# A change to a kernel

A Trainium2 kernel in Tile. Each change is traced through the code before it is run; then its result is given, and at the end why.

## The inputs

The reference program's inputs, by name, type and shape:

~~~text
x: float32 [2, 256, 256]
ctx_1024: float32 [2, 4096, 256]
mask_BxS2_bk0: bool [2, 4096]
mask_BxS2_ik0: int32 [2, 4096]
L0_xattn_Wq: float32 [256, 256]
L0_xattn_bq: float32 [256]
L0_xattn_Wk: float32 [256, 256]
L0_xattn_bk: float32 [256]
L0_xattn_Wv: float32 [256, 256]
L0_xattn_bv: float32 [256]
L0_xattn_Wo: float32 [256, 256]
L0_xattn_bo: float32 [256]
L0_attn_scale1: float32 [256]
L0_attn_scale2: float32 [256]
L0_attn_gamma: float32 [256]
L0_attn_qkv_w: float32 [768, 256]
L0_attn_proj_w: float32 [256, 256]
L0_attn_proj_b: float32 [256]
L0_attn_conv1_w: float32 [512, 256]
L0_attn_conv1_b: float32 [512]
L0_attn_conv2_w: float32 [256, 512]
L0_attn_conv2_b: float32 [256]
L0_ffn_w1_w: float32 [1024, 256]
L0_ffn_w1_s: float32 [1024]
L0_ffn_w2_w: float32 [1024, 256]
L0_ffn_w2_s: float32 [1024]
L0_ffn_h1_w: float32 [1024, 1024]
L0_ffn_h1_s: float32 [1024]
L0_ffn_h2_w: float32 [1024, 1024]
L0_ffn_h2_s: float32 [1024]
L0_ffn_w3_w: float32 [256, 1024]
L0_ffn_w3_s: float32 [256]
L1_xattn_Wq: float32 [256, 256]
L1_xattn_bq: float32 [256]
L1_xattn_Wk: float32 [256, 256]
L1_xattn_bk: float32 [256]
L1_xattn_Wv: float32 [256, 256]
L1_xattn_bv: float32 [256]
L1_attn_Wq: float32 [256, 256]
L1_attn_Wk: float32 [256, 256]
L1_attn_Wv: float32 [256, 256]
L1_attn_gamma: float32 [1]
L1_ffn_gate_w: float32 [8, 256]
L1_ffn_w_gate: float32 [8, 128, 256]
L1_ffn_w_up: float32 [8, 128, 256]
L1_ffn_w_down: float32 [8, 256, 128]
L2_xattn_Wq: float32 [256, 256]
L2_xattn_bq: float32 [256]
L2_xattn_Wk: float32 [256, 256]
L2_xattn_bk: float32 [256]
L2_xattn_Wv: float32 [256, 256]
L2_xattn_bv: float32 [256]
L2_attn_W_k: float32 [256, 256]
L2_attn_W_v: float32 [256, 256]
L2_attn_W_o: float32 [256, 256]
L2_ffn_router_w: float32 [256, 8]
L2_ffn_router_b: float32 [8]
L2_ffn_routed_w1: float32 [8, 256, 128]
L2_ffn_routed_w3: float32 [8, 256, 128]
L2_ffn_routed_w2: float32 [8, 128, 256]
L2_ffn_shared_w1: float32 [2, 256, 128]
L2_ffn_shared_w3: float32 [2, 256, 128]
L2_ffn_shared_w2: float32 [2, 128, 256]
L3_xattn_q_w: float32 [256, 256]
L3_xattn_q_b: float32 [256]
L3_xattn_k_w: float32 [256, 256]
L3_xattn_k_b: float32 [256]
L3_xattn_v_w: float32 [256, 256]
L3_xattn_v_b: float32 [256]
L3_attn_Wq: float32 [256, 256]
L3_attn_Wk: float32 [256, 256]
L3_attn_Wv: float32 [512, 256]
L3_attn_Wg: float32 [512, 256]
L3_attn_Wo: float32 [256, 512]
L3_attn_gnorm_w: float32 [128]
L3_ffn_wq: float32 [256, 256]
L3_ffn_bq: float32 [256]
L3_ffn_wk: float32 [256, 256]
L3_ffn_bk: float32 [256]
L3_ffn_wv: float32 [256, 256]
L3_ffn_bv: float32 [256]
L3_ffn_wo: float32 [256, 256]
L3_ffn_bo: float32 [256]
L3_ffn_ln1_g: float32 [256]
L3_ffn_ln1_b: float32 [256]
L3_ffn_ln2_g: float32 [256]
L3_ffn_ln2_b: float32 [256]
L3_ffn_wr: float32 [256, 8]
L3_ffn_w1: float32 [8, 256, 1024]
L3_ffn_b1: float32 [8, 1024]
L3_ffn_w2: float32 [8, 1024, 256]
L3_ffn_b2: float32 [8, 256]
~~~

## The kernel

This version passes the check below. Parts that the changes do not touch are left out, as marked.

~~~python
# ... lines 1 to 4 stand in the diff
import concourse.tile as tile
from concourse import mybir
from concourse.bass_utils import run_bass_kernel_spmd
F32 = mybir.dt.float32
F32R = mybir.dt.float32r
BF16 = mybir.dt.bfloat16
U8 = mybir.dt.uint8
I32 = mybir.dt.int32
AF = mybir.ActivationFunctionType
ALU = mybir.AluOpType
AX = mybir.AxisListType
PSUM = bass.MemoryType.PSUM
DRAM = bass.MemoryType.DRAM
P = 128
B, S, D, L = 2, 256, 256, 4096
NTOK = B * S
NT = NTOK // P
QT = S // P
HEADS, HD = 16, 16
# ... lines 24 to 29 left out
STACK = 6 * HD
# ... lines 31 to 123 left out
    for i, parts in enumerate(SLOTS):
        at = 0
        for name, r, n, _ in parts:
# ... lines 127 to 176 left out
    eye = np.eye(P, dtype=np.float32)
    tri = (p[:, None] <= p[None, :]).astype(np.float32)
    diag = (p[:, None] // HD == p[None, :] // HD).astype(np.float32)
    slot = np.broadcast_to(p.astype(np.float32), (P, P))
    first = np.broadcast_to(8.0 - np.arange(8, dtype=np.float32), (P, 8))
    half = np.where(p[:, None, None] // HD + 8 * np.arange(2)[None, :, None] == np.arange(HEADS)[None, None, :], -0.5, 0.0)
# ... lines 183 to 201 left out
    at, places = 0, {}
# ... lines 203 to 206 left out
COL_AT, NCOL = _places([(n, k) for n, k, _ in COLS])
ROW_AT, NROW = _places([(n, k) for n, k, _ in ROWS])
CONST_AT, NCONST = _places([(n, c.shape[1]) for n, c in _consts()])
def host_arrays(a):
    w = np.zeros((len(SLOTS), P, SLOT), np.float32)
    for i, parts in enumerate(SLOTS):
        at = 0
        for _, r, n, layout in parts:
            w[i, :, at : at + r * n] = layout(a).reshape(P, r * n)
            at += r * n
    cols = np.zeros((P, NCOL), np.float32)
# ... lines 218 to 220 left out
    ctx = a["ctx_1024"].reshape(B * L, D)
    return {
# ... lines 223 to 227 left out
        "w": w,
        "cols": cols,
# ... lines 230 to 235 stand in the diff
    def __getitem__(self, k):
        return Pair(self.h[k], self.l[k])
    def rearrange(self, *a, **k):
        return Pair(self.h.rearrange(*a, **k), self.l.rearrange(*a, **k))
    def to_broadcast(self, shape):
        return Pair(self.h.to_broadcast(shape), self.l.to_broadcast(shape))
class Weight:
    def __init__(self, k, name):
        self.k, self.name = k, name
        self.slot, self.at, self.r, self.n = PART_AT[name]
        self.got = {}
    def __call__(self, c, lo=0, hi=None):
        a, b = c * self.n + lo, c * self.n + (self.n if hi is None else hi)
        i = a // 512
        assert (b - 1) // 512 == i
        if i not in self.got:
            self.got[i] = self.k.load_weight(self.slot, self.at + i * 512)
        return self.got[i][:, a - i * 512 : b - i * 512]
# ... lines 254 to 267 stand in the diff
    def __init__(self, ctx, tc, ins, out):
        self.tc, self.nc, self.ins, self.out = tc, tc.nc, ins, out
        self.n = 0
        pool = lambda name, **k: ctx.enter_context(tc.tile_pool(name=name, **k))
        self.pools = {c: pool(c, bufs=n) for c, (_, n) in CLASSES.items()}
        self.fix = pool("fix", bufs=1)
# ... lines 274 to 280 stand in the diff
    def t(self, pool, shape, tag, dt=F32, **k):
        self.n += 1
        return pool.tile(shape, dt, tag=tag, name=f"{tag}_{self.n}", **k)
    def tile(self, cls, shape, dt=F32):
        assert int(np.prod(shape[1:])) * SIZE[dt] <= CLASSES[cls][0], (cls, shape)
        return self.t(self.pools[cls], shape, cls, dt)
    def small(self, shape, tag, dt=F32, **k):
        return self.t(self.sm, shape, tag, dt, **k)
    def pair(self, cls, n=512):
        t = self.tile(cls, [P, 2, n], F32R)
        return Pair(t[:, 0, :], t[:, 1, :])
    def psum(self, cls="mm"):
        return self.t(self.ps[cls], [P, 512], cls)
    def psum2(self, cls="mm"):
        return self.psum(cls).rearrange("p (t d) -> p t d", t=2)
    def weight(self, name):
        if name not in self.wts:
            self.wts[name] = Weight(self, name)
        return self.wts[name]
    def load_weight(self, slot, at):
        raw = self.tile("raw", [P, 512])
# ... lines 302 to 306 left out
        at = COL_AT[name][0] + i
        return self.cols[:, at : at + n]
    def col_pair(self, name, i=0, n=1):
        at = COL_AT[name][0] + i
        return self.colp[:, at : at + n]
    def row(self, name, at=0, n=None):
        a, size = ROW_AT[name]
        n = n or size
        r = self.tile("t2", [P, n]) if n > 256 else self.t(self.rowp, [P, n], "row")
        load = self.nc.sync.dma_start(r, self.ins["rows"][0:1, a + at : a + at + n].to_broadcast([P, n]))
# ... lines 317 to 323 left out
        load = self.nc.sync.dma_start(c, self.ins["consts"][:, a + at : a + at + n])
# ... lines 325 to 327 left out
    def after(self, inst, gate=None):
        gate = gate or self.gate
        self.tc.add_manual_dep(inst.ins, gate.ins.name, mybir.DependencyInfo(mybir.DependencyClass.Sync, mybir.DependencyReason.DATA), reason="not before its stage")
    def copy(self, out, in_):
        self.flip ^= 1
        if self.flip:
            self.nc.vector.tensor_copy(out, in_)
        else:
            self.nc.scalar.copy(out, in_)
    def split(self, dst, src, low=None):
        self.nc.scalar.copy(dst.h, src)
        (low or self.nc.gpsimd).tensor_tensor(dst.l, src, f32(dst.h), ALU.subtract)
    def split_v(self, dst, src):
        self.nc.vector.tensor_copy(dst.h, src)
        self.nc.gpsimd.tensor_tensor(dst.l, src, f32(dst.h), ALU.subtract)
    def split_ps(self, dst, ps, bias=None, scale=None):
        nc = self.nc
        if bias is not None:
            nc.scalar.activation(dst.h, ps, AF.Identity, bias=bias)
            nc.vector.scalar_tensor_tensor(dst.l, ps, bias, f32(dst.h), ALU.add, ALU.subtract)
        elif scale is not None:
            nc.scalar.activation(dst.h, ps, AF.Identity, scale=scale)
            nc.vector.scalar_tensor_tensor(dst.l, ps, scale, f32(dst.h), ALU.mult, ALU.subtract)
# ... lines 351 to 358 stand in the diff
    def chain(self, ps, terms):
        for i, (a, b) in enumerate(terms):
            self.mm3(ps, a, b, i == 0, i == len(terms) - 1)
    def proj_t(self, ps, w, xT, m):
        self.chain(ps, [(w(c, m * P, (m + 1) * P), x) for c, x in enumerate(xT)])
    def proj(self, ps, xT, t, w, lo=0, hi=None):
        self.chain(ps, [(x[:, t * P : (t + 1) * P], w(c, lo, hi)) for c, x in enumerate(xT)])
    def proj_both(self, xT, w):
        ps = self.psum2()
        for t in range(QT):
            self.proj(ps[:, t, :], xT, t, w)
        return ps
# ... lines 371 to 383 left out
        xn = self.tile("t2", [P, QT, D])
# ... lines 385 to 402 left out
                u = self.tile("t2", [P, 2, S])
# ... lines 404 to 413 left out
    def proj_t_all(self, w, xT, bias=None, scale=None):
        out = self.pair("t4").rearrange("p (c n) -> p c n", c=2)
        ps = self.psum2()
# ... lines 417 to 429 left out
        xb = self.tile("t2", [P, QT, D])
        self.nc.gpsimd.tensor_tensor(xb, x, self.both(row), ALU.add)
        return xb
    def context_t(self, at):
        out = []
        for c in range(2):
            raw = self.tile("raw", [P, 512])
            self.nc.sync.dma_start(raw, self.ins["ctxT"][c * P : (c + 1) * P, at : at + 512])
            out.append(self.pair("ctx"))
            self.split(out[c], raw)
        return out
    def x_queries(self, b, pre, scale):
        nc = self.nc
        xnT = self.normed_t(self.x[b])
        qT = self.proj_t_all(self.weight(f"{pre}.wq"), xnT, bias=f"{pre}.bq")
        qk = self.proj_t_all(self.weight(f"{pre}.wk"), qT, scale=scale)
        ps = self.psum()
        self.chain(ps[0:1, :S], [(self.col_pair(f"{pre}.bk", c), qT[c]) for c in range(2)])
        qrow = self.tile("t2", [1, S])
        nc.vector.tensor_scalar(qrow, ps[0:1, :S], scale, None, ALU.mult)
        ps = self.psum()
# ... lines 451 to 455 left out
    def x_scores(self, b, queries, masked=False):
# ... lines 457 to 460 left out
        for k in range(8):
            at = b * L + k * 512
            cT = self.context_t(at)
            if masked:
# ... lines 465 to 475 stand in the diff
                    nc.vector.reduce_max(mx[:, q, k : k + 1], part, axis=AX.X)
                else:
                    nc.vector.tensor_scalar(part, ps, qb[:, q : q + 1], LEAST, ALU.add, ALU.max, accum_out=mx[:, q, k : k + 1])
        return s, mx
    def x_exp(self, scores):
        nc = self.nc
# ... lines 482 to 517 stand in the diff
        for t in range(QT):
            self.nc.vector.scalar_tensor_tensor(y[:, t, :], ps[:, t, :], ri[:, t : t + 1], xb[:, t, :], ALU.mult, ALU.add)
        self.x[b] = y
    def x_plain_out(self, b, pre, oT, ri):
        xb = self.add_row(self.x[b], self.row(f"{pre}.bv"))
        self.scaled_plus(b, self.proj_both(oT, self.weight(f"{pre}.wv")), ri, xb)
    def x0_bias(self):
        ps = self.psum()
# ... lines 526 to 530 left out
        xb = self.add_row(self.x[b], self.bo)
        cT = self.proj_t_all(self.weight("x0.wv"), oT)
# ... lines 533 to 536 left out
        xr = self.tile("t2", [P, QT, D])
# ... lines 538 to 543 left out
        return self.transposed(self.tiles(xr), scale=scale)
    def a0(self, b):
        nc = self.nc
        wq, wkv, proj = (self.weight(f"a0.{n}") for n in ("q", "kv", "proj"))
# ... lines 548 to 552 left out
        ps = self.psum2()
        for m in range(2):
            self.proj_t(ps[:, m, :], wq, xrT, m)
        sq = self.tile("t2", [P, 2, S])
        nc.scalar.activation(sq, ps, AF.Square)
        qT = self.tile("t2", [P, 2, S])
        nc.scalar.activation(qT, sq, AF.Exp, scale=-0.5)
        kx = self.tile("t2", [P, QT, D])
        v = self.tile("t2", [P, QT, 2, P])
# ... lines 562 to 564 left out
            sq = self.tile("t2", [P, 256])
# ... lines 566 to 568 left out
        kv = self.tile("t2", [P, 2, 256])
# ... lines 570 to 579 left out
        o = self.tile("t2", [P, QT, D])
# ... lines 581 to 594 left out
        oT = self.transposed(self.tiles(o))
        ps = self.proj_both(oT, proj)
        y = self.tile("t2", [P, QT, D])
        u = self.tile("t2", [P, QT, D])
# ... lines 599 to 602 left out
        hT = []
# ... lines 604 to 608 left out
            g = self.tile("t2", [P, S])
# ... lines 610 to 612 left out
        base = self.tile("t2", [P, QT, D])
        nc.gpsimd.tensor_tensor(base, x, y, ALU.add)
        ps = self.proj_both(hT, conv2)
        u = self.tile("t2", [P, QT, D])
# ... lines 617 to 620 left out
    def f0_in(self, b, h):
        nc = self.nc
        w1, w2 = self.weight("f0.w1"), self.weight("f0.w2")
        xnT = self.normed_t(self.x[b])
        for m in range(8):
# ... lines 626 to 628 left out
            g = self.tile("t2", [P, 2, S])
            nc.scalar.activation(g[:, 0, :], ps[:, 0, :], AF.Silu, scale=self.col("f0.w1", m))
            nc.vector.scalar_tensor_tensor(g[:, 1, :], ps[:, 1, :], self.col("f0.w2", m), g[:, 0, :], ALU.mult, ALU.mult)
# ... lines 632 to 638 stand in the diff
            w = self.weight(f"f0.{name}.{i}")
            pss = [self.psum() for m in range(2)]
            for c in range(8):
                for m in range(2):
                    self.mm3(pss[m], w(c, m * P, (m + 1) * P), h[c], c == 0, c == 7)
# ... lines 644 to 650 stand in the diff
    def f0_out(self, b, h):
        nc = self.nc
        ps = self.proj_both([x[:, b * S : (b + 1) * S] for x in h], self.weight("f0.w3"))
        u = self.tile("t2", [P, QT, D])
# ... lines 655 to 658 left out
    def a1(self, b):
# ... lines 660 to 662 left out
        xnT = self.transposed(self.tiles(xn))
# ... lines 664 to 667 left out
        base = self.tile("t2", [P, QT, D])
        nc.gpsimd.tensor_tensor(base, self.x[b], xn, ALU.add)
        ps = self.psum2()
        for t in range(QT):
            self.chain(ps[:, t, :], [(gT[c][:, t * P : (t + 1) * P], fT[c]) for c in range(2)])
        nm = self.small([P, QT], "nm2")
        nc.vector.tensor_reduce(nm, ps, axis=AX.X, op=ALU.max, negate=True)
        p = self.tile("t2", [P, QT, S])
        su = self.small([P, QT], "su2")
# ... lines 677 to 680 left out
        pT = self.transposed(self.tiles(p))
        ps = self.psum2()
# ... lines 683 to 685 left out
        u = self.tile("t2", [P, QT, D])
# ... lines 687 to 690 left out
    def logits(self, xT, gate, bias=None):
        nc = self.nc
        ps = self.psum()
        self.chain(ps[:8, :S], [(self.col_pair(gate, 8 * c, 8), xT[c]) for c in range(2)])
        lgT = self.tile("t2", [8, S])
        nc.scalar.copy(lgT, ps[:8, :S])
        ps = self.psum()[:, : QT * 8].rearrange("p (t e) -> p t e", t=QT)
# ... lines 698 to 711 left out
        nc.vector.reduce_max(mx, v, axis=AX.X)
        at = self.small([P, n, 8], "fm_at")
# ... lines 714 to 716 left out
        nc.vector.reduce_max(most, at, axis=AX.X)
# ... lines 718 to 728 left out
        xnT = self.normed_t(self.x[b])
# ... lines 730 to 737 left out
        wg, wu = self.weight("f1.wg"), self.weight("f1.wu")
        hs = [self.tile("big", [P, 8 * P]) for t in range(QT)]
# ... lines 740 to 744 left out
                g = self.tile("t2", [P, 512])
# ... lines 746 to 752 left out
        ps = self.psum2()
# ... lines 754 to 761 left out
    def thirds(self, parts, v, tmp):
        nc = self.nc
        nc.scalar.copy(parts[0], v)
        nc.vector.tensor_tensor(tmp, v, parts[0], ALU.subtract)
# ... lines 766 to 772 stand in the diff
        return dst
    def stack(self, rows, cls):
        halves = [self.tile(cls, [rows, HEADS // 2, S], BF16) for i in range(2)]
        for x in halves:
            self.after(self.nc.gpsimd.memset(x[STACK:rows, :, :], 1.0))
        return halves
    def fill(self, halves, src, order):
        for n, x in enumerate(halves):
            for i, c in enumerate(order):
                part = src[c, n * P : (n + 1) * P, :].rearrange("(h r) t -> r h t", r=HD)
# ... lines 783 to 786 left out
    def mh_queries(self, w, xT, bias, tag, cls):
        nc = self.nc
        ps = self.psum2()
        q = self.tile("t2", [P, 2, S])
        for m in range(2):
            self.proj_t(ps[:, m, :], w, xT, m)
            nc.vector.tensor_scalar(q[:, m, :], ps[:, m, :], self.col(bias, m), 0.25, ALU.add, ALU.mult)
        src = self.parts_out(q, tag)
        qs = self.stack(STACK + 4, cls)
        for x in qs:
# ... lines 797 to 823 stand in the diff
        nc.vector.tensor_tensor(tmp, nm, parts[:, 0, :], ALU.subtract)
        nc.vector.tensor_copy(parts[:, 1, :], tmp)
        nc.vector.tensor_tensor(parts[:, 2, :], tmp, parts[:, 1, :], ALU.subtract)
        for jj in range(2):
            ps = self.psum("tp")
            for i in range(4):
# ... lines 830 to 836 stand in the diff
        n = nk // P
        query = self.head(qs)
        for k in range(n):
            p = self.tile(cls, [P, 4, S])
            for hp in range(2):
                ps = self.psum2()
# ... lines 843 to 849 stand in the diff
                    lhsT=v(k, j),
                    rhs=p[:, j, :],
# ... lines 852 to 862 stand in the diff
        ri = self.small([P, QT, 4], "mh_ri")
        nc.vector.reciprocal(ri, ps4[:, :, :, HD])
        nc.vector.tensor_mul(
            o[:, :, g * 64 : (g + 1) * 64].rearrange("p t (j d) -> p t j d", j=4),
            ps4[:, :, :, :HD],
            ri.unsqueeze(3).to_broadcast([P, QT, 4, HD]),
        )
    def a2_merged(self):
        nc = self.nc
        wk, wv = self.weight("a2.wkT"), self.weight("a2.wv")
        u = self.tile("t2", [P, 2, P])
# ... lines 874 to 879 left out
    def a2(self, b):
        nc = self.nc
        wk, wo = self.weight("a2.wkT"), self.weight("a2.wo")
        rows = STACK + 6
        xnT = self.normed_t(self.x[b])
        ps = self.psum2()
        for m in range(2):
            self.proj_t(ps[:, m, :], wk, xnT, m)
        q = self.tile("t2", [P, 2, S])
        nc.vector.tensor_copy(q, ps)
        sq = self.tile("t2", [P, 2, S])
        nc.scalar.activation(sq, ps, AF.Square)
        src = self.parts_out(q, f"qd2{b}")
        ps = self.psum()
        for m in range(2):
# ... lines 895 to 901 stand in the diff
        ks, qs = self.stack(rows, "big"), self.stack(rows, "big")
        self.fill(ks, src, KEY_PARTS)
        self.fill(qs, src, QUERY_PARTS)
# ... lines 905 to 907 left out
        v = self.tile("t2", [P, QT, HEADS, HD + 1])
        self.after(nc.gpsimd.memset(v[:, :, :, HD], 1.0))
        ps = self.proj_both(xnT, wk)
        for t in range(QT):
            self.copy(v[:, t, :, :HD], ps[:, t, :].rearrange("p (h d) -> p h d", d=HD))
        o = self.tile("t2", [P, QT, D])
# ... lines 914 to 920 stand in the diff
        for c in range(2):
            self.mm3(ps[:, c, :], self.bd[:, c, :], oT[c])
        self.split_ps(mT, ps)
# ... lines 924 to 926 left out
    def f2_gates(self, b):
        nc = self.nc
        xnT = self.normed_t(self.x[b])
# ... lines 930 to 942 left out
        h2 = self.small([P, QT, 8], "gh")
# ... lines 944 to 949 left out
        hs = [self.tile("big", [P, 8 * P]) for t in range(QT)]
        shared = self.tile("t2", [P, QT, 2 * P])
# ... lines 952 to 956 left out
                g = self.tile("t2", [P, 512])
# ... lines 958 to 964 left out
            g = self.tile("t2", [P, 256])
# ... lines 966 to 968 left out
    def f2_down(self, b, hs, shared):
        w2, s2 = self.weight("f2.w2"), self.weight("f2.s2")
        hT = self.transposed(hs, 8, "big") + self.transposed(self.tiles(shared), 2, "big")
        self.down(b, hT, [w2(e) for e in range(8)] + [s2(e) for e in range(2)])
    def kv_setup(self):
# ... lines 974 to 980 stand in the diff
        nc.gpsimd.memset(mf, 1.0)
# ... lines 982 to 1060 stand in the diff
        gw = gn.unsqueeze(1).to_broadcast([P, 4, P])
        xnT = self.normed_t(self.x[b])
        turn = self.const("turn", self.tile("t2", [P, 2 * S])).rearrange("p (i n) -> p i n", i=2)
        qT = self.tile("t2", [P, 2, S])
        kT = self.tile("t4", [P, 2, 2, S])
        self.after(nc.gpsimd.memset(kT[64:, 0, :, :], 0.0))
        self.after(nc.gpsimd.memset(kT[:64, 1, :, :], 0.0))
        for i, n in enumerate("qk"):
            ps = [self.psum2(), self.psum2()]
            for j, w in enumerate((f"a3.w{n}", f"a3.w{n}s")):
                for m in range(2):
                    self.proj_t(ps[j][:, m, :], self.weight(w), xnT, m)
            u, w = self.tile("t2", [P, 2, S]), self.tile("t2", [P, 2, S])
            nc.vector.tensor_mul(u, ps[0], self.both(turn[:, 0, :]))
            nc.vector.tensor_mul(w, ps[1], self.both(turn[:, 1, :]))
            if i == 0:
                nc.gpsimd.tensor_tensor(qT, u, w, ALU.add)
            else:
                nc.gpsimd.tensor_tensor(kT[:64, 0, :, :], u[:64], w[:64], ALU.add)
                nc.vector.tensor_tensor(kT[64:, 1, :, :], u[64:], w[64:], ALU.add)
        v, gg = self.tile("big", [P, QT, 512]), self.tile("big", [P, QT, 512])
        for i in range(QT):
            ps = self.psum()
            self.proj(ps, xnT, i, self.weight("a3.wv"))
            nc.vector.tensor_copy(v[:, i, :], ps)
            ps = self.psum()
            self.proj(ps, xnT, i, self.weight("a3.wg"))
            nc.scalar.activation(gg[:, i, :], ps, AF.Silu)
            g4 = gg[:, i, :].rearrange("p (h n) -> p h n", h=4)
            nc.gpsimd.tensor_tensor(g4, g4, gw, ALU.mult)
        on = self.tile("big", [P, QT, 512])
        aT = []
        for h in range(4):
            decay = self.const("decay", self.tile("t2", [P, 512]), 512 * h, 512).rearrange("p (t n) -> p t n", t=2)
            c = h // 2
            ps = self.psum2()
            for t in range(QT):
                nc.tensor.matmul(ps[:, t, :], lhsT=kT[:, h % 2, c, t * P : (t + 1) * P], rhs=qT[:, c, :], start=True, stop=True)
            aT.append(self.tile("t2", [P, 2, S]))
            nc.vector.tensor_mul(aT[h], ps, decay)
        for t in range(QT):
# ... lines 1102 to 1105 left out
            sq = self.tile("t2", [P, 4, P])
# ... lines 1107 to 1112 left out
            u = self.tile("t2", [P, 4, P])
            nc.vector.tensor_mul(u, ps, rs.unsqueeze(2).to_broadcast([P, 4, P]))
            nc.gpsimd.tensor_tensor(on[:, t, :], u.rearrange("p h n -> p (h n)"), gg[:, t, :], ALU.mult)
        onT = self.transposed(self.tiles(on), 4)
        y = self.new_x(b)
        nc.vector.tensor_add(y, self.proj_both(onT, self.weight("a3.wo")), self.x[b])
        self.x[b] = y
    def f3_attn(self, b):
        nc = self.nc
        rows = STACK + 3
        wk, wv, wo = (self.weight(f"f3.{n}") for n in ("wk", "wv", "wo"))
        xn = self.layernorm(self.x[b])
        hT = self.transposed(self.tiles(self.layernorm(xn)), scale="f3.g1", bias="f3.c1")
        qs = self.mh_queries(self.weight("f3.wq"), hT, "f3.bq", f"qdf{b}", "big")
        kk = self.tile("t2", [P, 2, S])
        ps = self.psum2()
        for m in range(2):
            self.proj_t(ps[:, m, :], wk, hT, m)
            nc.vector.tensor_scalar(kk[:, m, :], ps[:, m, :], self.col("f3.bk", m), None, ALU.add)
        src = self.parts_out(kk, f"kdf{b}")
        ks = self.stack(rows, "big")
        self.fill(ks, src, KEY_PARTS)
        bv = self.row("f3.bv").rearrange("p (h d) -> p h d", d=HD)
        v = self.tile("t2", [P, QT, HEADS, HD + 1])
        self.after(nc.gpsimd.memset(v[:, :, :, HD], 1.0))
        ps = self.proj_both(hT, wv)
        for t in range(QT):
            nc.vector.tensor_add(v[:, t, :, :HD], ps[:, t, :].rearrange("p (h d) -> p h d", d=HD), bv)
        o = self.tile("t2", [P, QT, D])
# ... lines 1142 to 1151 stand in the diff
        nc.vector.tensor_add(y, self.proj_both(oT, wo), xb)
        base = self.new_x(b)
        nc.gpsimd.tensor_tensor(base, self.x[b], y, ALU.add)
        h2 = self.layernorm(y)
        nc.vector.tensor_mul(h2, h2, self.both(self.row("f3.g2")))
        nc.gpsimd.tensor_tensor(h2, h2, self.both(self.row("f3.c2")), ALU.add)
        return h2, base
    def moe(self, h2s, base):
# ... lines 1160 to 1162 left out
        for b in range(B):
            hT = self.transposed(self.tiles(h2s[b]))
# ... lines 1165 to 1167 left out
        nc.vector.reduce_max(mx, lg, axis=AX.X)
# ... lines 1169 to 1171 left out
        su = sm("r_su", 1)
        nc.vector.reduce_sum(su, pr, axis=AX.X)
# ... lines 1174 to 1176 left out
        _, hot1 = self.first_max(pr, "a")
        _, hot2 = self.first_max(self.without(lg, hot1), "b")
        nc.vector.tensor_copy(m[:, :, :8], hot1)
        nc.vector.tensor_copy(m[:, :, 8:], hot2)
        ps = self.psum()
# ... lines 1182 to 1204 left out
        gate, gk = sm("r_gate"), sm("r_gk")
# ... lines 1206 to 1212 left out
        self.gate = nc.vector.tensor_scalar(place, place, -1.0, None, ALU.add)
# ... lines 1214 to 1218 left out
        pm = []
        gT = [self.pair("big") for e in range(8)]
        for i in range(NT):
            pm.append(self.tile("ctx", [P, 8, cap], F32R))
            gm = self.tile("t4", [P, 8, cap])
# ... lines 1224 to 1232 left out
        for half in range(2):
# ... lines 1234 to 1243 left out
        for e in range(8):
# ... lines 1245 to 1251 left out
                h = self.tile("t2", [P, 512])
# ... lines 1253 to 1260 left out
            ps = self.psum("acc")
            self.chain(ps[:, :D], [(hT[f], w2(f)) for f in range(8)])
            u = self.tile("t2", [P, D])
# ... lines 1264 to 1270 stand in the diff
        for b in range(B):
            ps = self.psum2()
# ... lines 1273 to 1275 left out
            o = self.tile("t2", [P, QT, D])
# ... lines 1277 to 1280 left out
        self.eye = self.const("eye")
# ... lines 1282 to 1286 left out
        self.cols = self.t(self.fix, [P, NCOL], "cols")
# ... lines 1288 to 1299 left out
        self.ones = one.to_broadcast([P, P])
        self.first, self.diag = self.const("first"), self.const("diag")
        self.half = self.const("half").rearrange("p (m h) -> p m h", m=2)
# ... lines 1303 to 1307 left out
    def x_layer(self, pre, scale, masked, out, then, between=None):
# ... lines 1309 to 1311 left out
        for b in range(B):
            e, ri = self.x_exp(s[b])
            oT = self.x_values(b, e)
# ... lines 1315 to 1317 left out
    def run(self):
        self.setup()
        self.kv_setup()
        self.x_layer("x0", 1.0 / 16.0, True, self.x0_out_first, self.a0)
        self.a0(1)
# ... lines 1323 to 1331 stand in the diff
        self.a1(1)
        g = [self.f1_gates(b) for b in range(B)]
# ... lines 1334 to 1351 stand in the diff
            self.x0_bias()
        self.x0_out(b, oT, ri)
def kernel(**inputs):
    arrays = host_arrays({k: np.asarray(v) for k, v in inputs.items()})
    nc = bacc.Bacc("TRN2", target_bir_lowering=False, num_devices=1)
    ins = {n: nc.dram_tensor(f"in_{n}", a.shape, mybir.dt.from_np(a.dtype), kind="ExternalInput").ap() for n, a in arrays.items()}
# ... lines 1358 to 1362 left out
~~~

## The check

Each version is built for the chip and then run in the instruction-level simulator with its race detector on. The run must end, and the outputs must be finite and agree with the reference within bounds. A version can fail by a data race, a semaphore race, a deadlock, NaN or inf, wrong values, a read of memory that it has not written, or a refusal by the build. The simulator fills memory that was never written with NaN and refuses most reads of bytes that still belong to an earlier tile. Tile gives a tile its slot at its first write; tiles of one tag take their slots in the order in which the code first writes them, while other ready work may be reordered; a deadlock over slots is found when the kernel is built. The race detector takes semaphore waits and drains, with what follows from them, as order. Queue order serves between TensorE's matmuls and transposes, except in the row-tile case below; on another engine it does not order a compute instruction's write after an earlier compute instruction's read, whatever the distance. It also counts as data races, when nothing orders them, two engines on one PSUM bank and 32-partition quadrant, reads included; two matmuls from different row tiles of one tiling mode into one bank and quadrant; and two Pool instructions in which different Q7 cores both read or both write the same 16 partitions, the cores being counted from each operand's start partition. A wait on an engine's compute instruction covers its earlier compute instructions. Most reads of SBUF or PSUM bytes last written under another tensor's name are refused, padding included.

## Change 1, to the kernel above

~~~diff
--- before.py
+++ after.py
@@ -1,4 +1,5 @@
 from contextlib import ExitStack
+from functools import partial
 import numpy as np
 import concourse.bacc as bacc
 import concourse.bass as bass
@@ -230,6 +231,9 @@
         "rows": np.concatenate([a[key].reshape(-1) for _, _, key in ROWS])[None, :],
         "consts": np.ascontiguousarray(np.concatenate([c for _, c in _consts()], axis=1)),
     }
+def run(steps):
+    for _ in steps:
+        pass
 class Pair:
     def __init__(self, h, l):
         self.h, self.l = h, l
@@ -254,14 +258,15 @@
 def f32(ap):
     return ap.bitcast(F32)
 CLASSES = {
-    "big": (4096, 16),
+    "big": (4096, 12),
     "ctx": (4096, 4),
-    "t4": (4096, 6),
+    "t4": (4096, 5),
     "pt": (4096, 2),
-    "w": (4096, 10),
+    "w": (4096, 11),
     "t2": (2176, 9),
-    "raw": (2048, 4),
-    "kp": (4352, 1),
+    "raw": (2048, 3),
+    "fill": (4096, 4),
+    "fv": (2176, 3),
 }
 SIZE = {F32: 4, F32R: 4, BF16: 2, U8: 1, I32: 4}
 class Perceiver:
@@ -274,7 +279,7 @@
         self.xp = pool("x", bufs=2)
         self.rowp = pool("row", bufs=3)
         self.sm = pool("small", bufs=2)
-        self.ps = {c: pool(f"ps_{c}", bufs=n, space=PSUM) for c, n in (("mm", 4), ("tp", 2), ("acc", 2))}
+        self.ps = {c: pool(f"ps_{c}", bufs=n, space=PSUM) for c, n in (("mm", 4), ("tp", 2), ("acc", 1), ("fill", 1))}
         self.dram = pool("dram", bufs=1, space=DRAM)
         self.flip, self.gate = 0, None
         self.wts = {}
@@ -351,8 +356,8 @@
         else:
             nc.scalar.copy(dst.h, ps)
             nc.vector.tensor_tensor(dst.l, ps, f32(dst.h), ALU.subtract)
-    def mm3(self, ps, a, b, start=True, stop=True):
-        mm = self.nc.tensor.matmul
+    def mm3(self, ps, a, b, start=True, stop=True, shared=False):
+        mm = partial(self.nc.tensor.matmul, skip_group_check=shared)
         mm(ps, lhsT=a.h, rhs=b.h, start=start, stop=False)
         mm(ps, lhsT=a.h, rhs=b.l, start=False, stop=False)
         mm(ps, lhsT=a.l, rhs=b.h, start=False, stop=stop)
@@ -465,11 +470,12 @@
                 gone = self.tile("t2", [P, 512], U8)
                 nc.sync.dma_start(gone, self.ins["keep"][b : b + 1, k * 512 : (k + 1) * 512].to_broadcast([P, 512]))
                 nc.vector.tensor_scalar(gone, gone, 0.0, None, ALU.is_equal)
-            s.append(self.tile("big", [P, QT, 512]))
+            if k % 2 == 0:
+                s.append([self.tile("big", [P, 2, 512]) for q in range(QT)])
             for q in range(QT):
                 ps = self.psum()
                 self.chain(ps, [(qk[c][:, q * P : (q + 1) * P], cT[c]) for c in range(2)])
-                part = s[k][:, q, :]
+                part = s[k // 2][q][:, k % 2, :]
                 if masked:
                     nc.scalar.activation(part, ps, AF.Identity, bias=qb[:, q : q + 1])
                     nc.vector.copy_predicated(part, gone, self.neg.to_broadcast([P, 512]))
@@ -482,36 +488,35 @@
         s, mx = scores
         nm = self.small([P, QT], "nm")
         nc.vector.tensor_reduce(nm, mx, axis=AX.X, op=ALU.max, negate=True)
-        su = self.small([P, QT, 8], "su")
-        for k in range(8):
+        su = self.small([P, QT, 4], "su")
+        for k in range(4):
             for q in range(QT):
-                nc.scalar.activation(s[k][:, q, :], s[k][:, q, :], AF.Exp, bias=nm[:, q : q + 1], accum_out=su[:, q, k : k + 1])
+                nc.scalar.activation(s[k][q], s[k][q], AF.Exp, bias=nm[:, q : q + 1], accum_out=su[:, q, k : k + 1])
         ri = self.small([P, QT], "ri")
         nc.vector.reduce_sum(ri, su, axis=AX.X)
         nc.vector.reciprocal(ri, ri)
         return s, ri
     def x_values(self, b, s):
         nc = self.nc
-        acc = [self.psum("acc")[:, :S] for c in range(2)]
+        acc = self.psum2("acc")
         for k in range(0, L // P, 2):
             at = b * L + k * P
             raw = self.tile("raw", [P, 2, D])
             nc.sync.dma_start(raw, self.ins["ctx"][at : at + 2 * P, :].rearrange("(k p) d -> p k d", p=P))
             cx = self.pair("ctx").rearrange("p (k d) -> p k d", k=2)
-            self.split(cx, raw)
+            self.split_v(cx, raw)
             ps = self.psum2("tp")
             for kk in range(2):
                 at = (k + kk) % 4 * P
                 for q in range(QT):
-                    nc.tensor.transpose(ps[:, kk, q * P : (q + 1) * P], s[k // 4][:, q, at : at + P], self.eye)
+                    nc.tensor.transpose(ps[:, kk, q * P : (q + 1) * P], s[k // 8][q][:, k // 4 % 2, at : at + P], self.eye)
             pT = self.pair("pt").rearrange("p (k n) -> p k n", k=2)
             self.split_ps(pT, ps)
             for kk in range(2):
                 for c in range(2):
-                    self.mm3(acc[c], cx[:, kk, c * P : (c + 1) * P], pT[:, kk, :], k + kk == 0, k + kk == L // P - 1)
+                    self.mm3(acc[:, c, :], cx[:, kk, c * P : (c + 1) * P], pT[:, kk, :], k + kk + c == 0, k + kk == L // P - 1, shared=True)
         oT = self.pair("t4").rearrange("p (c n) -> p c n", c=2)
-        for c in range(2):
-            self.split_ps(oT[:, c, :], acc[c])
+        self.split_ps(oT, acc)
         return [oT[:, 0, :], oT[:, 1, :]]
     def scaled_plus(self, b, ps, ri, xb):
         y = self.new_x(b)
@@ -632,7 +637,7 @@
             if len(h) == m:
                 h.append(self.pair("big"))
             self.split_v(h[m][:, b * S : (b + 1) * S], g[:, 1, :])
-    def f0_mid(self, h, name):
+    def f0_mid(self, h, name, classes):
         nc = self.nc
         out = []
         for i in range(4):
@@ -644,7 +649,7 @@
             for m in range(2):
                 g = self.tile("t2", [P, NTOK])
                 nc.scalar.activation(g, pss[m], AF.Gelu, scale=self.col(f"f0.{name}", 2 * i + m))
-                out.append(self.pair("big"))
+                out.append(self.pair(classes[len(out) // 4]))
                 nc.vector.tensor_copy(out[-1].h, g)
                 nc.vector.tensor_tensor(out[-1].l, g, f32(out[-1].h), ALU.subtract)
         return out
@@ -766,7 +771,7 @@
         nc.vector.tensor_copy(parts[1], tmp)
         nc.vector.tensor_tensor(parts[2], tmp, parts[1], ALU.subtract)
     def parts_out(self, v, tag):
-        parts = self.tile("kp", [P, 3, 2, S], BF16)
+        parts = self.tile("t4", [P, 3, 2, S], BF16)
         self.thirds([parts[:, i, :, :] for i in range(3)], v, self.tile("t2", [P, 2, S]))
         dst = self.t(self.dram, [3, D, S], tag, BF16)
         self.nc.sync.dma_start(dst.rearrange("i (m p) t -> p i m t", p=P), parts)
@@ -797,27 +802,28 @@
             nc.gpsimd.memset(x[STACK : STACK + 3, :, :], 0.0)
         self.fill(qs, src, QUERY_PARTS)
         return qs
-    def mh_shift(self, qs, g, keys, rows, nk):
+    def mh_shift(self, qs, g, keys, rows, nk, tags=("tp",)):
         nc = self.nc
         w = min(nk, 512)
         pm = self.small([P, 4, QT, nk // w], f"pm{nk}", bufs=2)
         query = self.head(qs)
-        for j in range(4):
-            for t in range(QT):
-                lhsT = query(4 * g + j)[:rows, t * P : (t + 1) * P]
-                if w == 512:
-                    for k in range(nk // w):
-                        ps = self.psum("tp")
-                        nc.tensor.matmul(ps, lhsT=lhsT, rhs=keys(j, k * w, w), start=True, stop=True)
+        turn = 0
+        for k in range(nk // w):
+            for j in range(4):
+                ps = None
+                for t in range(QT):
+                    if ps is None or w == 512:
+                        ps = self.psum(tags[turn % len(tags)])
+                        turn += 1
+                    out = ps if w == 512 else ps[:, t * w : (t + 1) * w]
+                    nc.tensor.matmul(out, lhsT=query(4 * g + j)[:rows, t * P : (t + 1) * P], rhs=keys(j, k * w, w), start=True, stop=True)
+                    if w == 512:
                         nc.vector.reduce_max(pm[:, j, t, k : k + 1], ps, axis=AX.X)
-                else:
-                    if t == 0:
-                        ps = self.psum2("tp")
-                    nc.tensor.matmul(ps[:, t, :], lhsT=lhsT, rhs=keys(j, 0, w), start=True, stop=True)
-                    if t == QT - 1:
-                        nc.vector.reduce_max(pm[:, j, :, 0], ps, axis=AX.X)
+                if w < 512:
+                    nc.vector.reduce_max(pm[:, j, :, k], ps.rearrange("p (t n) -> p t n", t=QT), axis=AX.X)
+            yield
         nm = self.small([P, 4 * QT], "mh_nm", bufs=2)
-        nm_at = nc.vector.tensor_reduce(nm, pm.rearrange("p j t k -> p (j t) k"), axis=AX.X, op=ALU.max, negate=True)
+        nc.vector.tensor_reduce(nm, pm.rearrange("p j t k -> p (j t) k"), axis=AX.X, op=ALU.max, negate=True)
         parts = self.small([P, 3, 4 * QT], "mh_parts", BF16, bufs=2)
         tmp = self.small([P, 4 * QT], "mh_tmp", bufs=2)
         nc.vector.tensor_copy(parts[:, 0, :], nm)
@@ -830,7 +836,6 @@
                 nc.tensor.matmul(ps[STACK : STACK + 3, i * P : (i + 1) * P], lhsT=parts[:, :, 4 * jj + i], rhs=self.eyeb, start=True, stop=True)
             h = 4 * g + 2 * jj
             self.copy(qs[h // 8][STACK : STACK + 3, h % 8 : h % 8 + 2, :], ps[STACK : STACK + 3, :].rearrange("p (j n) -> p j n", j=2))
-        return nm_at
     def mh_apply(self, qs, g, keys, rows, nk, v, o, cls, scale=1.0):
         nc = self.nc
         acc = self.psum("acc")
@@ -843,7 +848,7 @@
                 for jj in range(2):
                     j = 2 * hp + jj
                     nc.tensor.matmul(ps[:, jj, :], lhsT=keys(j, k * P, P), rhs=query(4 * g + j)[:rows, :], start=True, stop=True)
-                nc.scalar.activation(p[:, 2 * hp : 2 * hp + 2, :], ps, AF.Exp, scale=scale)
+                self.mark = nc.scalar.activation(p[:, 2 * hp : 2 * hp + 2, :], ps, AF.Exp, scale=scale)
             for j in range(4):
                 nc.tensor.matmul(
                     acc[STRIP * j : STRIP * j + HD + 1, :S],
@@ -852,11 +857,12 @@
                     start=k == 0,
                     stop=k == n - 1,
                 )
+            yield
         self.ot_turn ^= 1
         oT = self.ots[self.ot_turn]
         for j in range(4):
             self.copy(oT[STRIP * j : STRIP * j + HD + 1, :], acc[STRIP * j : STRIP * j + HD + 1, :S])
-        ps = self.psum("acc")
+        ps = self.psum("tp")
         for t in range(QT):
             nc.tensor.transpose(ps[:, t * P : (t + 1) * P], oT[:, t * P : (t + 1) * P], self.eye)
         ps4 = ps[:, :S].rearrange("p (t j r) -> p t j r", t=QT, j=4)
@@ -895,7 +901,7 @@
             nc.tensor.matmul(ps[:HEADS, :S], lhsT=self.half[:, m, :], rhs=sq[:, m, :], start=m == 0, stop=m == 1)
         norm = self.tile("t2", [HEADS, 2, S])
         nc.vector.tensor_copy(norm[:, 0, :], ps[:HEADS, :S])
-        parts = self.tile("kp", [HEADS, 3, S], BF16)
+        parts = self.tile("t2", [HEADS, 3, S], BF16)
         self.thirds([parts[:, i, :] for i in range(3)], norm[:, 0, :], norm[:, 1, :])
         nd = self.t(self.dram, [3, HEADS, S], f"nd{b}", BF16)
         nc.sync.dma_start(nd.rearrange("i h t -> h i t"), parts)
@@ -914,7 +920,7 @@
         key = self.head(ks)
         for g in range(4):
             keys = lambda j, at, n: key(4 * g + j)[:, at : at + n]
-            self.mh_apply(qs, g, keys, rows, S, lambda k, j: v[:, k, 4 * g + j, :], o, "ctx", scale=0.5)
+            run(self.mh_apply(qs, g, keys, rows, S, lambda k, j: v[:, k, 4 * g + j, :], o, "ctx", scale=0.5))
         oT = self.transposed(self.tiles(o))
         mT = self.pair("t4").rearrange("p (c n) -> p c n", c=2)
         ps = self.psum2()
@@ -974,7 +980,6 @@
         nc = self.nc
         self.kd = [self.t(self.dram, [3, D, L], f"kd{b}", BF16) for b in range(B)]
         self.vd = [self.t(self.dram, [4, P, L // P, 4 * (HD + 1)], f"vd{b}") for b in range(B)]
-        self.kv_at = 0
         mi = self.tile("t2", [B * L // P, P], I32)
         nc.sync.dma_start(mi, self.ins["drop"].rearrange("b (k p) -> (b k) p", p=P))
         mf = self.tile("t2", [B * L // P, 4, P], BF16)
@@ -982,79 +987,100 @@
         nc.vector.tensor_scalar(mf[:, 3, :], mi, 0.0, -BIG, ALU.is_gt, ALU.mult)
         self.md = self.t(self.dram, [4, B, L], "md", BF16)
         nc.sync.dma_start(self.md.rearrange("r b (k p) -> (b k) r p", p=P), mf)
-    def kv(self, count):
-        nc = self.nc
-        wk, wv = Weight(self, "x3.wk"), Weight(self, "x3.wv")
-        for n in range(self.kv_at, self.kv_at + count):
-            b, n = n // 8, n % 8
-            cT = self.context_t(b * L + n * 512)
+    def kv(self):
+        nc = self.nc
+        wk, wv = (self.weight(f"x3.{n}") for n in ("wk", "wv"))
+        before = last = None
+        for n in range(B * L // 256):
+            b, at = n // (L // 256), n % (L // 256) * 256
+            raw = self.tile("fv", [P, 2, 256])
+            load = nc.sync.dma_start(raw, self.ins["ctxT"][:, n * 256 : (n + 1) * 256].rearrange("(c p) n -> p c n", p=P))
+            if before is not None:
+                self.after(load, before)
+            cT = self.pair("fill").rearrange("p (c n) -> p c n", c=2)
+            nc.vector.tensor_copy(cT.h, raw)
+            nc.gpsimd.tensor_tensor(cT.l, raw, f32(cT.h), ALU.subtract)
+            ps = self.psum2("fill")
             for m in range(2):
-                ps = self.psum()
-                self.chain(ps, [(wk(c, m * P, (m + 1) * P), cT[c]) for c in range(2)])
-                part = self.tile("kp", [P, 3, 512], BF16)
-                tmp = self.tile("t2", [P, 512])
+                self.chain(ps[:, m, :], [(wk(c, m * P, (m + 1) * P), cT[:, c, :]) for c in range(2)])
+            part = self.tile("fill", [P, 2, 3, 256], BF16)
+            tmp = self.tile("fv", [P, 2, 256])
+            for m in range(2):
                 bias = self.col("x3.bk", m)
-                nc.scalar.activation(part[:, 0, :], ps, AF.Identity, bias=bias)
-                nc.vector.scalar_tensor_tensor(tmp, ps, bias, part[:, 0, :], ALU.add, ALU.subtract)
-                nc.vector.tensor_copy(part[:, 1, :], tmp)
-                last = nc.gpsimd.tensor_tensor(part[:, 2, :], tmp, part[:, 1, :], ALU.subtract)
-                nc.sync.dma_start(self.kd[b].rearrange("i d n -> d i n")[m * P : (m + 1) * P, :, n * 512 : (n + 1) * 512], part)
-            v = self.tile("kp", [P, 4, 4, 4, HD + 1])
-            self.after(nc.gpsimd.memset(v[:, :, :, :, HD], 1.0), last)
-            for k in range(0, 4, 2):
-                ps = self.psum2()
-                for t in range(2):
-                    self.chain(ps[:, t, :], [(cT[c][:, (k + t) * P : (k + t + 1) * P], wv(c)) for c in range(2)])
-                for t in range(2):
-                    self.copy(v[:, :, k + t, :, :HD], ps[:, t, :].rearrange("p (g j d) -> p g j d", g=4, d=HD))
+                before = nc.scalar.activation(part[:, m, 0, :], ps[:, m, :], AF.Identity, bias=bias)
+                nc.vector.scalar_tensor_tensor(tmp[:, m, :], ps[:, m, :], bias, part[:, m, 0, :], ALU.add, ALU.subtract)
+            nc.vector.tensor_copy(part[:, :, 1, :], tmp)
+            nc.gpsimd.tensor_tensor(part[:, :, 2, :], tmp, part[:, :, 1, :], ALU.subtract)
+            for m in range(2):
+                nc.sync.dma_start(self.kd[b].rearrange("i d n -> d i n")[m * P : (m + 1) * P, :, at : at + 256], part[:, m, :, :])
+            ps = self.psum2("fill")
+            for k in range(2):
+                self.chain(ps[:, k, :], [(cT[:, c, k * P : (k + 1) * P], wv(c)) for c in range(2)])
+            v = self.tile("fv", [P, 4, 2, 4, HD + 1])
+            ones = nc.gpsimd.memset(v[:, :, :, :, HD], 1.0)
+            if last is not None:
+                self.after(ones, last)
+            for k in range(2):
+                last = nc.scalar.copy(v[:, :, k, :, :HD], ps[:, k, :].rearrange("p (g j d) -> p g j d", g=4, d=HD))
             nc.sync.dma_start(
-                self.vd[b][:, :, 4 * n : 4 * n + 4, :].rearrange("g p k e -> p g k e"),
+                self.vd[b][:, :, at // P : at // P + 2, :].rearrange("g p k e -> p g k e"),
                 v.rearrange("p g k j d -> p g k (j d)"),
             )
-        self.kv_at += count
-    def x3_keys(self, b, g, gate):
-        nc = self.nc
-        half = L // 2
-        ks = []
-        for j in range(4):
-            h = 4 * g + j
-            ks.append([self.tile("big", [STACK + 4, half], BF16) for i in range(2)])
-            for i, k in enumerate(ks[j]):
+    def x3_keys(self, b, g, gate=None):
+        nc = self.nc
+        n = L // 4
+        ks = [[self.tile("big", [STACK + 4, 2, n], BF16) for jj in range(2)] for i in range(4)]
+        for i in range(4):
+            cols = slice(i * n, (i + 1) * n)
+            for jj in range(2):
+                h, k = 4 * g + 2 * jj, ks[i][jj]
                 for r, c in enumerate(KEY_PARTS):
-                    self.after(nc.sync.dma_start(k[r * HD : (r + 1) * HD, :], self.kd[b][c, h * HD : (h + 1) * HD, i * half : (i + 1) * half]), gate)
-                self.after(nc.sync.dma_start(k[STACK:, :], self.md[:, b, i * half : (i + 1) * half]), gate)
-        return lambda j, at, n: ks[j][at // half][:, at % half : at % half + n]
+                    part = self.kd[b][c, h * HD : (h + 2) * HD, cols].rearrange("(h r) n -> r h n", r=HD)
+                    load = nc.sync.dma_start(k[r * HD : (r + 1) * HD, :, :], part)
+                    if gate is not None:
+                        self.after(load, gate)
+                more = self.md[:, b, cols].unsqueeze(1).to_broadcast([4, 2, n])
+                load = nc.sync.dma_start(k[STACK:, :, :], more)
+                if gate is not None:
+                    self.after(load, gate)
+        return lambda j, at, w: ks[at // n][j // 2][:, j % 2, at % n : at % n + w]
     def x3_values(self, b, g, gate):
         vs = []
         for i in range(4):
             vs.append(self.tile("t2", [P, 8, 4, HD + 1]))
             self.after(self.nc.sync.dma_start(vs[i].rearrange("p k j d -> p k (j d)"), self.vd[b][g, :, 8 * i : 8 * i + 8, :]), gate)
         return lambda k, j: vs[k // 8][:, k % 8, j, :]
-    def x3(self):
+    def x3(self, then):
         nc = self.nc
         rows = STACK + 4
         bv = self.row("x3.bv")
         steps = [(b, g) for b in range(B) for g in range(4)]
-        qs, xb, o, keys, gates = {}, {}, {}, {}, {}
+        qs, xb, o, keys, vals = {}, {}, {}, {}, {}
         def ready(i):
             b, g = steps[i]
             if g == 0:
                 xnT = self.normed_t(self.x[b])
-                gates.setdefault(0, self.gate)
                 xb[b] = self.add_row(self.x[b], bv)
                 qs[b] = self.mh_queries(self.weight("x3.wq"), xnT, "x3.bq", f"qd3{b}", "t4")
                 o[b] = self.tile("t2", [P, QT, D])
-            keys[i] = self.x3_keys(b, g, gates[0] if i == 0 else gates[i - 1])
-            gates[i] = self.mh_shift(qs[b], g, keys[i], rows, L)
-        ready(0)
+            gate = self.gate if i == 0 else self.mark if i > 1 else None
+            keys[i] = self.x3_keys(b, g, self.gate if i == 0 else None)
+            vals[i] = self.x3_values(b, g, self.gate if i == 0 else self.mark)
+            return self.mh_shift(qs[b], g, keys[i], rows, L, ("tp", "tp", "fill"))
+        run(ready(0))
         for i, (b, g) in enumerate(steps):
-            if i + 1 < len(steps):
-                ready(i + 1)
-            self.mh_apply(qs[b], g, keys.pop(i), rows, L, self.x3_values(b, g, gates[i]), o[b], "ctx")
+            apply = self.mh_apply(qs[b], g, keys.pop(i), rows, L, vals.pop(i), o[b], "ctx")
+            next(apply)
+            shift = ready(i + 1) if i + 1 < len(steps) else iter(())
+            for k, _ in enumerate(apply):
+                if k % 4 == 1:
+                    next(shift, None)
+            run(shift)
             if g == 3:
                 y = self.new_x(b)
                 nc.gpsimd.tensor_tensor(y, o[b], xb[b], ALU.add)
                 self.x[b] = y
+                then(b)
     def a3(self, b):
         nc = self.nc
         gn = self.row("a3.gn")
@@ -1142,10 +1168,10 @@
         key = self.head(ks)
         for g in range(4):
             keys = lambda j, at, n, g=g: key(4 * g + j)[:, at : at + n]
-            self.mh_shift(qs, g, keys, rows, S)
+            run(self.mh_shift(qs, g, keys, rows, S))
         for g in range(4):
             keys = lambda j, at, n, g=g: key(4 * g + j)[:, at : at + n]
-            self.mh_apply(qs, g, keys, rows, S, lambda k, j: v[:, k, 4 * g + j, :], o, "ctx")
+            run(self.mh_apply(qs, g, keys, rows, S, lambda k, j: v[:, k, 4 * g + j, :], o, "ctx"))
         xb = self.add_row(xn, self.row("f3.bo"))
         oT = self.transposed(self.tiles(o))
         y = self.tile("t2", [P, QT, D])
@@ -1264,7 +1290,7 @@
             nc.vector.tensor_add(u, ps[:, :D], self.row("f3.b2", D * e, D))
             nc.vector.tensor_scalar(u, u, 1.0 - 0.2, None, ALU.mult)
             if e % 2 == 0:
-                yp = self.pair("big").rearrange("p (e d) -> p e d", e=2)
+                yp = self.pair("fill").rearrange("p (e d) -> p e d", e=2)
             ye.append(yp[:, e % 2, :])
             self.split(ye[e], u)
             self.gate = added
@@ -1323,9 +1349,8 @@
         h = []
         for b in range(B):
             self.f0_in(b, h)
-        self.kv(5)
-        h = self.f0_mid(h, "h1")
-        h = self.f0_mid(h, "h2")
+        h = self.f0_mid(h, "h1", ("big", "ctx"))
+        h = self.f0_mid(h, "h2", ("big", "big"))
         for b in range(B):
             self.f0_out(b, h)
         self.x_layer("x1", 1.0, False, lambda b, o, r: self.x_plain_out(b, "x1", o, r), self.a1)
@@ -1334,18 +1359,18 @@
         hs = [self.f1_up(*g[b]) for b in range(B)]
         for b in range(B):
             self.f1_down(b, hs[b])
-        self.kv(5)
         self.x_layer("x2", 4.0, False, lambda b, o, r: self.x_plain_out(b, "x2", o, r), lambda b: (self.a2_merged(), self.a2(b)))
         self.a2(1)
         g = [self.f2_gates(b) for b in range(B)]
         hs = [self.f2_up(*g[b]) for b in range(B)]
         for b in range(B):
             self.f2_down(b, *hs[b])
-        self.kv(6)
-        self.x3()
-        for b in range(B):
+        self.kv()
+        f = []
+        def then(b):
             self.a3(b)
-        f = [self.f3_attn(b) for b in range(B)]
+            f.append(self.f3_attn(b))
+        self.x3(then)
         self.moe([x for x, _ in f], [x for _, x in f])
     def x0_out_first(self, b, oT, ri):
         if b == 0:
~~~

### Trace

1. Hunks in order.
 - `partial` imported; module-level `run(steps)` drains a generator.
 - CLASSES: big 16→12, t4 6→5, w 10→11, raw 4→3, kp gone, fill 4 × 4096 and fv 3 × 2176 new.
 - PSUM: mm 4, tp 2, acc 2→1, fill 1.
 - `mm3` takes `shared`.
 - x_scores/x_exp: score tiles regrouped as `s[k // 2][q][:, k % 2, :]`.
 - x_values: one acc bank for both c.
 - f0_mid: output classes per group of four.
 - parts_out moves to t4; a2 norm parts to t2.
 - mh_shift becomes a generator, keys chunk outermost; mh_apply becomes a generator, its transpose bank moves to tp.
 - kv: 32 steps of 256 columns in fill/fv.
 - x3_keys: 8 tiles [100, 2, 1024]; x3 prefetches values, interleaves shift i+1 with apply i, and calls `then(b)` at g == 3.
 - f3 wraps calls in `run`; ye moves to fill.
 - run(): `then(b)` does a3(b), then f3_attn(b), inside x3.

2. Space. Listed classes before: 65536+16384+24576+8192+40960+19584+8192+4352 = 187776 bytes. After: 49152+16384+20480+8192+45056+19584+6144+16384+6528 = 187904. Growth is 128 bytes per partition. The other pools cannot be totalled from the print. PSUM: 4+2+1+1 = 8 banks, which is exactly what the Trainium skill's PSUM page gives.

3. Scores. L/512 = 8 chunks, so s has 4 entries of two tiles [P, 2, 512], 4096 bytes each. x_values at k = 0 reads `s[0][q][:, 0, 0:128]`; at k = 14, kk = 1: s[1], half 14//4%2 = 1, column 384; at k = 30, kk = 1: s[3], half 1, column 384. All are inside. `su` has 4 columns, all written by k in range(4).

4. Shared acc bank. Does c = 1 lose its sum, or add to stale data? `start` is true only at k+kk+c == 0. The skill's PSUM page says that this start clears the bits of the whole bank over the written quadrants, and that a later write without it overwrites where the bit is clear. The first c = 1 matmul hence overwrites columns 256..511 and later ones add. Both c read the same cx and pT tiles, so the c = 1 product is not ready sooner. The arithmetic holds.

5. kv. Last trip n = 31: b = 1, at = 3840; ctxT columns 7936..8191. `part[:, m, :, :]` is [P, 3, 256] and matches the kd slice. v is 4·2·4·17·4 = 2176 bytes, the fv size. ps is emptied by ACT and DVE before the second fill tile; raw, tmp and v rotate over 3 slots. The first trip skips both gates through the None tests. GpSimd only touches SBUF here.

6. x3_keys. `kd[b][c, h*HD:(h+2)*HD, cols]` as r h n lands on [16, 2, 1024]; md is broadcast to [4, 2, 1024]. The lambda picks tile at//1024, pair j//2, row j%2, with h = 4g+2jj. For j = 3, at = 3584, w = 512: ks[3][1][:, 1, 512:1024]. In bounds, and every byte read has a load.

7. Interleave, big slots. Keys i hold 8 of 12. Keys i+1 take 4; its ks[2] needs ks[0] of i, whose last read is apply k = 7, and ks[3] needs ks[1], whose last read is k = 15. After `next(apply)`, enumerate index 1 is apply k = 2. Shift chunks then follow indices 1, 5, 9, 13, 17, 21, 25, 29. Chunk 4 (ks[2]) comes at apply k = 18, chunk 6 (ks[3]) at k = 26. Both come after the needed reads, so this rotation moves.

8. Values, t2. At step 2: xb, o and 4 of vals[1] make 6, vals[2] takes 3, and its fourth tile waits for apply k = 7. That also moves.

9. `then(0)` runs after step 3, when ready(4) has already loaded keys[4] and vals[4]. Are t2 slots left for a3(0)? xb[1] and 4 vals tiles hold 5 of 9. o[1] is unwritten. In the head loop, aT[0..3] and `decay` would need 4 + 1 more, 10 in all. Tiles aT[0..2] could be released early if the matmuls of both t run ahead; lines 1102 to 1105 are left out. This place is tight but not decided.

10. Weights, class w, 11 slots. `weight(name)` keeps one Weight object per name in `self.wts`, and `got` keeps its tile, so a3(1) reads the tiles a3(0) loaded. `load_weight` serves 512 columns per call. Lines 302 to 306 are left out, but `raw` is [P, 512] and a high/low pair of 512 fills one 4096-byte slot.
 - a3.wq, a3.wqs, a3.wk, a3.wks: n = 256, c = 0..1, one tile each: 4.
 - a3.wv, a3.wg: `proj` fills a [P, 512] bank, n = 512, c = 0 gives i = 0 and c = 1 gives i = 1: 2 each, 4.
 - a3.wo: onT has 4 chunks, n = 256, columns 0..1023: 2.
 The sum is 10.

11. Who frees those ten? Their last readers are in a3(1). Before the change, a3(0) and a3(1) ran back to back, and f3's weights came after. Now the order in the code is a3(0), f3_attn(0), steps 4..7, a3(1), f3_attn(1). f3_attn(0) needs f3.wq, f3.wk, f3.wv, f3.wo, each one tile. f3.wq in `mh_queries` takes slot 11. f3.wk, used by `self.proj_t(ps[:, m, :], wk, hT, m)`, needs a twelfth. x3.wq, x3.wk and x3.wv are already done and are not counted.

12. Can reordering bring a3(1) forward and free a slot? It needs `self.x[1] = y` from step 7, hence apply(4) to apply(7). Their PSUM scores use tag mm, and the p tiles use ctx. f3_attn(0) writes its own mm tile for wk, and its own ctx tiles in mh_apply, earlier in code order. First writes within a tag keep that order, so apply(4) cannot take its first mm or ctx tile before f3_attn(0) has written its own. f3_attn(0) waits for the f3.wk slot, that slot waits for a3(1), a3(1) waits for apply(7), and apply(7) waits for f3_attn(0). The cycle is closed. No printed line empties `self.wts` or makes a fresh Weight here.

13. Remaining places. f3_attn(0) in big: qs 2 + ks 2 + keys[4] 8 = 12, exactly full. t4: qs[1] 2, hT, parts: fits. ye in fill: 8 experts / 2 = 4 pairs, 4 slots. acc with one bank: each apply's bank is copied out before the next takes it; whether lines 1234 to 1243 hold two acc banks is not shown. The lambdas over g in a2 and f3 are consumed by `run` before g changes.

14. Weighing. The w cycle of steps 10 to 12 does not depend on timing: ten cached tiles that live into a3(1), plus four for f3_attn(0), against 11 slots, with later work pinned behind by tag order. The t2 squeeze of step 9 is of the same kind but only possible. The build is expected to stop with a deadlock over slots. What could overturn this is a release of cached weights in a left-out line.

Verdict before the run: it deadlocks (chance of passing: 9 in 100).

### Result

The version deadlocked.

~~~text
DeadlockException: Deadlock detected!
Tile w_2878_13486 (needed by I-13487, InstTensorCopy from kernel.py::343) is waiting for a slot of tag 'w' of pool 'w' (bufs=11); all of that tag's slots are held by w_2793_13147, w_2795_13164, w_2801_13188, w_2803_13205, w_2810_13231, w_2812_13236, w_2815_13249, w_2817_13254, w_2850_13365, w_2852_13370, w_2869_13439.
Tile raw_3873_17491 (needed by I-17492, InstDMACopy from kernel.py::307) is waiting for a slot of tag 'raw' of pool 'raw' (bufs=3); all of that tag's slots are held by raw_2877_13484, raw_2887_13532, raw_2972_13862.
Tile big_2986_13915 (needed by I-13923, InstDMACopy from kernel.py::1039) is waiting for a slot of tag 'big' of pool 'big' (bufs=12); all of that tag's slots are held by big_2601_12414, big_2602_12415, big_2603_12416, big_2604_12417, big_2605_12418, big_2606_12419, big_2607_12420, big_2608_12421, big_2873_13464, big_2874_13465, big_2882_13511, big_2883_13512.
If the tiles on a line above must be live at the same time, raise bufs= for their tag or give some of them another tag.
  line 1384, in kernel: with tile.TileContext(nc, schedule_with_timeline_sim=True) as tc, ExitStack() as ctx:
~~~

## Trying a fix

Steps 10 to 12 found this fault. The `w` line's eleven holders are a3's ten tiles, w_2793_13147 to w_2852_13370, and f3.wq, w_2869_13439; w_2878_13486 is f3.wk. The `raw` and `big` lines follow. A repair must end cached weights' lives between batches; `then` can empty `self.wts`.

~~~diff
--- before.py
+++ after.py
@@ -1371,4 +1371,5 @@
             self.a3(b)
             f.append(self.f3_attn(b))
+            self.wts.clear()
         self.x3(then)
         self.moe([x for x, _ in f], [x for _, x in f])
~~~

The tiles of a3(0) then have no reader in a3(1), so f3_attn(0) can reuse their slots; batch 1 loads fourteen fresh tiles, rotating through eleven slots after step 7. No space is added. In `big`, 8 + 2 + 2 = 12 still fits, and `t2` peaks near 9 of 9. The unprinted parts of `moe` with one acc bank, or a race that the deadlock hid, remain the main risks, enough to leave the outcome roughly even. Chance of passing: 54 in 100.

The patched version passed the check.

The run confirms that the weight cycle is gone and that the build and the check pass; the patched version was not run on a chip. The patch cures the fault. The try's "must end cached weights' lives" is too strong: fourteen `w` slots, if the space allowed them, or `a3(1)` placed before `f3_attn(0)` would also break this cycle. The patch gives up the reuse of a3's and f3's weights across batches: batch 1 loads and splits them again. The forecast's "`t2` peaks near 9 of 9" rests partly on left-out lines, and the pass does not prove that figure.

## Why change 1 failed

The deciding rule comes from the check's text: tiles of one tag are first written in code order, and a slot deadlock is found at build. A cached tile's slot is freed only after its last reader in the whole kernel, however far off the call that reads it.

In the kernel before the change the same `self.weight` lines were safe, since `a3(1)` followed `a3(0)` directly, before any f3 weight.

On a chip. The build stops while the instructions are being ordered, so no program exists and nothing reaches a chip.

The trace in hindsight. The trace's verdict, that it deadlocks, was right. Steps 10 to 12 decided it. Step 13's big count, 8 + 2 + 2 = 12, agrees with the twelve holders that the message lists.

Step 9's t2 squeeze (5 + 5 = 10 against 9) rested on left-out lines. The message lists no t2 tile as waiting, and the patched version passes with the t2 tiles of a3 unchanged, so it was not a second fault. Step 10's one slot per 512 columns was a guess that the count bears out. The mm and ctx ordering in step 12 is not named by the message. Step 13's "t4: ... fits" was given without a sum, and its open question about acc caused no failure in the patched version.

To carry over. When a change interleaves stages that used to run back to back, list the cached tiles whose last reader is in a later call of the same stage. Add them to what the code placed between needs, and compare with the tag's slots. An excess deadlocks only where that later call itself waits for the code between or for work ordered behind it; otherwise the later call can finish first and free its slots.
